# A change to a kernel

A Trainium2 kernel in raw Bass. Each change is traced through the code before it is run; then its result is given, and at the end why.

## The inputs

The reference program's inputs, by name, type and shape:

~~~text
x: float32 [4, 56, 56, 128]
L0_conv_ln1_w: float32 [128]
L0_conv_ln1_b: float32 [128]
L0_conv_w_qkv: float32 [128, 384]
L0_conv_b_qkv: float32 [384]
L0_conv_rpb: float32 [4, 49]
L0_conv_w_proj: float32 [128, 128]
L0_conv_b_proj: float32 [128]
L0_conv_ln2_w: float32 [128]
L0_conv_ln2_b: float32 [128]
L0_conv_w_fc1: float32 [128, 512]
L0_conv_b_fc1: float32 [512]
L0_conv_w_fc2: float32 [512, 128]
L0_conv_b_fc2: float32 [128]
L1_attn_Wq: float32 [128, 128]
L1_attn_bq: float32 [128]
L1_attn_Wk: float32 [128, 128]
L1_attn_bk: float32 [128]
L1_attn_Wv: float32 [128, 128]
L1_attn_bv: float32 [128]
L1_ffn_sigma: float32 [16]
L1_ffn_phi: float32 [4096, 16]
L1_ffn_M_u: float32 [4, 3, 128, 128]
L1_ffn_M_phi_plus: float32 [4, 16, 128, 128]
L1_ffn_M_phi_minus: float32 [4, 16, 128, 128]
L1_ffn_log_weights: float32 [4]
L1_ffn_gumbel: float32 [4]
~~~

## The kernel

This version passes the check below. Parts that the changes do not touch are left out, as marked.

~~~python
import concourse.bass as bass
from concourse import mybir
from concourse.alu_op_type import AluOpType as ALU
from contextlib import ExitStack
import numpy as np
F32 = mybir.dt.float32
BF16 = mybir.dt.bfloat16
I32 = mybir.dt.int32
ACT = mybir.ActivationFunctionType
NB, T, C, NH, HD = 4, 3136, 128, 4, 32
G = 98
TB = 112
NJ = 7
ROWS = NB * NJ
PW = 62
EPS = 1e-5
SC = HD ** -0.5
BIG = 1.0e30
FC, NCH, SLOTS = 28, 28, 784
TERMS = [(0, 0), (0, 1), (0, 2), (1, 0), (1, 1), (1, 2), (2, 0)]
KF = 16 * len(TERMS)
# ... lines 22 to 27 stand in the diff
    def tick(self, ins):
        self.n += 1
        ins.then_inc(self.sem, 1)
class Carver:
    def __init__(self, buf):
        self.buf, self.at = buf, 0
    def part(self, dims, parts=128):
        n = int(np.prod(dims))
        v = self.buf[0:parts, self.at:self.at + n]
        self.at += n
        if len(dims) == 2:
            return v.rearrange("p (a b) -> p a b", a=dims[0])
        if len(dims) == 3:
            return v.rearrange("p (a b c) -> p a b c", a=dims[0], b=dims[1])
        return v
def col_of(a):
    return a.rearrange("(p o) -> p o", o=1)
def row_of(a):
    return a.rearrange("(o p) -> o p", o=1).broadcast_to([128, a.shape[0]])
def spread_steps(plan, at, *events):
    plan.setdefault(at, []).extend(events)
MIDDLE = "q_mom m_mom c_mom u_mom m_norm c_norm u_norm p_mix".split()
def order_ab():
    first, rest, fill = {}, {}, {}
    def put(at, firsts="", rests="", fills="", n=0, half=0):
        for plan, kinds in ((first, firsts), (rest, rests), (fill, fills)):
            for k in kinds.split():
                spread_steps(plan, at, (k, 2 * n + half if k[2:] in ("mom", "norm") else n))
    for g in range(ROWS):
        b, i = g // NJ, g % NJ
        q0 = LEAD + NJ * (g - 2) - 2 if g > 1 else 3 * g
        put(q0, rests="q_mom", n=g)
        put(q0 + 1, rests="q_mom q_root", n=g, half=1)
        put(q0 + 2, rests="q_norm", n=g)
        put(q0 + 3, rests="q_norm", n=g, half=1)
        put(max(q0 + 4, LEAD + 3 + g if g < 3 else 0), rests="q_pre", n=g)
        put(q0 + 4, fills="q_turn", n=g)
        put(q0 + 5, firsts="q_xt", fills="q_qk", n=g)
        put(q0 + 6, firsts="q_keep", fills="q_value", n=g)
        put(q0 + 7, firsts="q_vadd", n=g)
        m0 = LEAD + NJ * g + 13
        put(m0, fills="m_proj", n=g)
# ... lines 70 to 84 left out
        a0 = LEAD + NT * b + 13 + 6 * NJ + 15
# ... lines 86 to 90 left out
        a1 = a0 + 3 + wait + (NJ, NJ, 4, 1)[b] * i
        put(a1 - (b == 3 and i > 0), rests="a_pre", n=g)
        put(a1, fills="a_apply", n=g)
        put(a1 + 1, firsts="a_add", rests="u_mom", n=g)
        put(a1 + 2, rests="u_mom u_root", n=g, half=1)
        put(a1 + 3 + wait, rests="u_norm", n=g)
        put(a1 + 4 + wait, rests="u_norm", n=g, half=1)
        if b == 0 and i in (3, 6):
            put(a1 + 5 + wait, rests="x_again", n=i // 4)
    put(LEAD + 10, rests="p_load")
    for i, at in enumerate((7, 8, 10, 11, 12, 14)):
        put(LEAD + at, rests="z_clear", n=i)
    put(LEAD + 16, rests="p_pick")
    put(LEAD + 17, rests="p_root")
    for i in range(4):
        put(LEAD + 14 + 4 * i, rests="x_load", n=i)
        put(LEAD + 56 + 4 * i, rests="x_load", n=4 + i)
    for c in range(9):
        u = LEAD + 16 + 14 * c
        for half in range(2):
            put(u + 4 * half, rests="p_fetch", n=2 * c + half)
            for i in range(2):
                put(u + 4 * half + i + 2, rests="p_mix", n=4 * c + 2 * half + i)
        put(u + 8, rests="p_sum", n=c)
        put(u + 9, fills="p_turn", n=c)
        for i in range(3):
            put(u + 10 + 2 * i, firsts="p_cast", n=3 * c + i)
        for i in range(2):
            put(u + 11 + 2 * i, firsts="p_rest", n=2 * c + i)
    p = LEAD + NT * 3 + 1
    put(p, rests="p_phi p_vload")
    for c in range(7):
        if c < 6:
            put(p + 3 + 6 * c, rests="p_vload", n=c + 1)
        for half in range(2):
            put(p + 4 + 6 * c + half, fills="p_vdft", n=2 * c + half)
        put(p + 6 + 6 * c, firsts="p_vf", n=c)
        for i in range(3):
            put(p + 7 + 6 * c + i, rests="p_cut", n=3 * c + i)
    f = LEAD + NT * 4 + 7
    put(f - 1, rests="f_rev")
    put(f - 1, rests="f_load", n=0)
    put(f - 1, rests="f_tables")
    put(f - 1, rests="f_load", n=1)
    for at, (w, i) in enumerate(SPECTRUM_ORDER):
        u = f + 1 if at < 2 else f + 3 + at // 2 if at < 60 else f + 33 + (at - 60) // 4
        if i < 2:
# ... lines 138 to 151 stand in the diff
            put(u, rests="w_load", n=x)
        if (w, i) in ((6, 5), (7, 5)):
            put(u, rests="t_load", n=w - 6)
        if w == 7 and i == 5:
            put(u, rests="u_load")
# ... lines 157 to 162 stand in the diff
    put(f + 29, rests="f_load", n=7)
    order = [("setup", 0)]
    tiles, done = NB * NT, []
    for u in range(max(max(first), max(rest), max(fill)) + 1):
        n = u - LEAD
        order += [("setup", i) for i, at in ((1, 2), (2, 6), (3, 11)) if u == at]
        tile = lambda *stages: [(k, n - lag) for lag, k in stages
                                if 0 <= n - lag < tiles and (k != "row" or (n - lag) % NJ == NJ - 1)]
        kept = tile((5, "keep"))
        order += tile((3, "inv")) + [x for x in kept if x not in done] + tile((7, "row")) + first.get(u, [])
        order += tile((4, "turn"), (3, "snorm"), (2, "prob"), (6, "out"), (3, "v_load"), (0, "scores"))
        parts = rest.get(u, [])
        gelu = [i + 1 for i, (k, _) in enumerate(parts) if k == "m_gelu"]
        if gelu and any(k == "q_norm" for k, _ in parts):
            done = tile((4, "keep"))
            parts = parts[:gelu[0]] + done + parts[gelu[0]:]
        cut = next((i + 1 for i, (k, _) in enumerate(parts) if k in MIDDLE), 0)
        order += parts[:cut] + tile((0, "smax")) + parts[cut:] + fill.get(u, [])
    return order
EMPTIED = {"q_turn": ("xtq q_xt",), "q_qk": ("q q_keep", "k q_keep"), "q_value": ("v q_vadd",), "m_proj": ("x1 m_add",),
           "m_turn": ("xtm m_xt",), "m_fc1": ("hid m_gelu", "hid m_gelu"), "m_fc1b": ("hid m_gelub", "hid m_gelub"),
           "m_fc2": ("x2 m_add2",), "m_cov": ("csum c_sum", "xta c_xt"), "a_kv": ("kvb a_kv",), "a_sum": ("kvs a_sum",),
           "a_apply": ("t2 a_add",), "p_turn": ("rest p_rest",), "p_vdft": ("vf p_vf",)}
def bank_table(order):
    at = {event: i for i, event in enumerate(order)}
    table, banks = {}, [(-1, None)] * 4
    for k, n in order:
        for f, by in enumerate(EMPTIED.get(k, ())):
            signal, event = by.split()
            if k == "p_vdft" and n % 2:
                table[k, n, f] = (table[k, n - 1, f][0], None)
                continue
            i = min(range(4), key=lambda i: banks[i][0])
            table[k, n, f] = (i, banks[i][1])
            by, done = {"m_fc1": (n, 4 * n + f + 1), "m_fc1b": (n, 4 * n + f + 3), "p_turn": (2 * n, 2 * n + 1),
                        "p_vdft": (n // 2, n // 2 + 1)}.get(k, (n, n + 1))
            banks[i] = (at[event, by], (signal, done))
    return table
class Front:
    def __init__(self, nc, ctx, D, S, chains):
        self.D, self.S = D, S
# ... lines 204 to 208 left out
        self.XR = sb("XR", [TB, 3 * NJ, 512])
# ... lines 210 to 217 left out
        self.XNu = [z.part([4, 128], TB) for _ in range(2)]
# ... lines 219 to 221 left out
        self.rs = [[z.part([4], TB) for _ in range(2)] for _ in range(4)]
        self.nb = [z.part([4], TB) for _ in range(2)]
# ... lines 224 to 256 left out
    def row(self, g):
        return self.XR[:, g % (3 * NJ), :]
    def rows(self, g):
        return self.row(g).rearrange("j (m c) -> j m c", m=4)
# ... lines 261 to 274 left out
    def tensor(self, e):
        S = self.S
        po = self.psum[6]
        for k, n in self.order:
            if k == "setup" and n == 0:
                e.wait_ge(S["d_first"], 16 * 5)
            elif k == "q_turn":
                e.wait_ge(S["xnq"], 2 * n + 2)
# ... lines 283 to 295 left out
            elif k == "scores":
                b, i, x = n // NT, n // 7 % 7, n % 7
                if x == 0:
                    e.wait_ge(S["q"], n // 7 + 1)
                    e.wait_ge(S["k"], NJ * b + min(i + 1, NJ - 1) + 1)
# ... lines 301 to 368 left out
            elif k == "a_kv":
                p = self.bank(e, k, n)
                e.wait_ge(S["csum"], NJ * n + NJ)
# ... lines 372 to 378 left out
            elif k == "a_apply":
                p = self.bank(e, k, n)
                e.wait_ge(S["xta"], n + 1)
                e.wait_ge(S["kvw"], 2 * (n // NJ) + 2)
# ... lines 383 to 408 left out
        S, D, col = self.S, self.D, self.col
# ... lines 410 to 418 left out
    def scalar(self, e):
        S, col = self.S, self.col
        for k, n in self.order:
            if k == "setup" and n == 0:
                self.load_columns(e)
                e.wait_ge(S["cleared"], 3)
                e.activation(col[0:TB, 15:16], self.XNc[0][:, 0, 128:129], ACT.Identity)
                e.wait_ge(S["d_first"], 16 * 5)
            elif k == "q_norm":
# ... lines 428 to 432 left out
                for m in (2 * h, 2 * h + 1):
                    ins = e.activation(self.XNq[g % 2][:, m, :], self.row(g)[:, 128 * m:128 * m + 128], ACT.Identity,
                                       bias=self.nb[g % 2][:, m:m + 1], scale=self.rs[0][g % 2][:, m:m + 1])
                ins.then_inc(S["xnq"], 1)
            elif k == "q_xt":
# ... lines 438 to 440 left out
                e.activation(self.XTq[n % 2], self.filled("q_turn", n)[:, 0:448], ACT.Identity, bias=col[:, 1:2],
                             scale=col[:, 0:1]).then_inc(S["xtq"], 1)
            elif k == "q_keep":
                b, i = n // NJ, n % NJ
# ... lines 445 to 450 left out
                e.activation(self.qT[b % 2][:, 448 * i:448 * i + 448].rearrange("c (x r w) -> c r x w", x=7, r=8),
                             p.rearrange("c (r x w) -> c r x w", r=8, x=7), ACT.Identity,
                             bias=col[:, 10:11], scale=-SC).then_inc(S["q"], 1)
# ... lines 454 to 459 left out
                e.activation(self.kP[b % 2][:, 3 + 8 * i:11 + 8 * i, 3:59], p.rearrange("c (r w) -> c r w", w=56),
                             ACT.Identity, bias=col[:, 3:4]).then_inc(S["k"], 1)
            elif k == "prob":
# ... lines 463 to 465 left out
                for j in range(2):
                    ins = e.activation(self.PB[n % 3][:, j, :], self.SB[n % 3][:, j, :], ACT.Exp,
                                       bias=self.mx[n % 4][:, j:j + 1], scale=-1.0,
# ... lines 469 to 477 left out
            elif k == "row":
# ... lines 479 to 484 left out
            elif k == "m_xt":
                if n == 0:
                    e.wait_ge(S["d_rest"], self.n_rest)
                e.wait_ge(S["tm"], n + 1)
                if n:
                    e.wait_ge(S["fc1"], 4 * n)
                e.activation(self.XTm, self.filled("m_turn", n)[:, 0:448], ACT.Identity, bias=col[:, 5:6],
                             scale=col[:, 4:5]).then_inc(S["xtm"], 1)
            elif k in ("m_gelu", "m_gelub"):
                if k == "m_gelu" and n >= 1:
                    e.wait_ge(S["fc2"], n)
                for f in (0, 1) if k == "m_gelu" else (2, 3):
                    e.wait_ge(S["fc1"], 4 * n + f + 1)
                    p = self.filled("m_fc1" if f < 2 else "m_fc1b", n, f % 2)
                    e.activation(self.HT[:, f, :], p[:, 0:448], ACT.Gelu, bias=col[:, 6 + f:7 + f]).then_inc(S["hid"], 1)
            elif k == "c_xt":
                e.wait_ge(S["tc"], n + 1)
                if n >= 8:
                    e.wait_ge(S["app"], n - 7)
                e.activation(self.XTa[n % 8], self.filled("m_cov", n, 1)[:, 0:448], ACT.Copy).then_inc(S["xta"], 1)
            elif k == "p_pick":
                e.wait_ge(S["pz"], 1)
                e.activation(self.tm[:, 4:8], self.tm[:, 0:4], ACT.Exp, accum_out=self.tm[:, 17:18]).then_inc(S["pexp"], 1)
            elif k == "p_cast":
                c, i = n // 3, n % 3
                wide = 512 if c < 8 else 384
                if i == 0:
                    e.wait_ge(S["mturn"], c + 1)
                else:
                    e.wait_ge(S["rest"], 2 * c + i)
                if c:
                    e.wait_ge(S[f"d_mo{i}"], 32 * c)
                src = self.filled("p_turn", c) if i == 0 else self.mr
                e.activation(self.mo[i][:, 0:wide], src[:, 0:wide], ACT.Copy).then_inc(S["cast"], 1)
            elif k == "p_root":
                for i in range(2):
                    if i == 0:
                        e.wait_ge(S["d_sg"], 16 * 4)
                    else:
                        e.wait_ge(S["root"], 1)
# ... lines 525 to 530 stand in the diff
                    e.wait_ge(S["root"], 2)
                else:
                    e.wait_ge(S["vcut"], n)
# ... lines 534 to 539 stand in the diff
        v.wait_ge(ch.sem, ch.n)
        for m in ms:
            ins = v.bn_aggr(self.mv[k][g % 2][:, m, :], self.st[:, m, :])
        ins.then_inc(self.S[f"var{k}"], 1)
        v.wait_ge(self.S[f"var{k}"], n + 1)
    def normed(self, v, k, n, x):
        g, ms = n // 2, (2 * (n % 2), 2 * (n % 2) + 1)
        if n % 2 == 0:
            v.wait_ge(self.S[f"rstd{k}"], g + 1)
        for m in ms:
            ins = v.tensor_scalar(x[:, m, 0:128], self.row(g)[:, 128 * m:128 * m + 128],
                                  self.mv[k][g % 2][:, m, 0:1], self.rs[k][g % 2][:, m:m + 1], ALU.subtract, ALU.mult)
        return ins
    def vector(self, v):
        S, ch = self.S, self.dve_steps
        for k, n in self.order:
            if k == "setup" and n == 0:
                v.wait_ge(S["cleared"], 3)
            elif k == "q_mom":
                g, h = n // 2, n % 2
                if h == 0 and g == 0:
                    v.wait_ge(S["d_xa"], 16)
                if h == 0 and g == 1:
                    v.wait_ge(S["d_xb"], 16)
                if h == 0 and g == 2:
                    v.wait_ge(S["d_xa"], 32)
                if h == 0 and g in (3, 7, 14):
                    v.wait_ge(S[f"d_x{g // NJ}"], 16 if g == 3 else 64)
                if h == 0 and g in (21, 25):
                    v.wait_ge(S["d_x3" if g == 21 else "d_xb"], 16 if g == 21 else 32)
                if h == 0 and g >= 2:
                    v.wait_ge(S["xnq"], 2 * g - 2)
                self.moments(v, 0, n)
            elif k == "q_vadd":
                if n == 0:
                    v.wait_ge(S["d_bv"], 16)
                if n >= 2:
                    v.wait_ge(S[f"d_vs{n % 2}"], 32 * (n // 2))
                v.wait_ge(S["vmm"], n + 1)
# ... lines 579 to 581 left out
            elif k == "smax":
# ... lines 583 to 589 left out
                for j in range(2):
                    ins = v.tensor_tensor_reduce(
                        out=self.SB[n % 3][:, j, :], in0=self.psum[2 + j][:, 0:140], in1=self.biasN[:, j, :],
                        scale=1.0, scalar=3.0e38, op0=ALU.add, op1=ALU.min,
# ... lines 594 to 598 left out
            elif k == "m_add":
                v.wait_ge(S["addp"], n + 1)
                v.wait_ge(S["proj"], n + 1)
                v.tensor_tensor(self.row(n), self.row(n), self.filled("m_proj", n)[0:TB, :], ALU.add).then_inc(S["x1"], 1)
# ... lines 603 to 609 left out
            elif k == "m_add2":
                v.wait_ge(S["addf"], n + 1)
                v.wait_ge(S["fc2"], n + 1)
                v.tensor_tensor(self.row(n), self.row(n), self.filled("m_fc2", n)[0:TB, :], ALU.add).then_inc(S["x2"], 1)
                v.wait_ge(S["x2"], n + 1)
            elif k == "c_norm":
                if n % 2 == 0 and n >= 4:
                    v.wait_ge(S["tc"], n // 2 - 1)
                self.normed(v, 2, n, self.XNc[n // 2 % 2]).then_inc(S["xnc"], 1)
            elif k == "c_sum":
                c, p = self.cs[n // NJ % 2][:, 0:129], self.filled("m_cov", n, 0)[:, 0:129]
                v.wait_ge(S["cov"], n + 1)
                if n % NJ == 0:
                    v.tensor_copy(c, p).then_inc(S["csum"], 1)
                else:
                    v.wait_ge(S["csum"], n)
                    v.tensor_tensor(c, c, p, ALU.add).then_inc(S["csum"], 1)
            elif k == "a_kv":
                p = self.filled(k, n)
                v.wait_ge(S["kvmm"], n + 1)
                kv, rb = self.kv, self.rowb
                if n:
                    v.wait_ge(S["app"], NJ * n)
                    v.wait_ge(S["addkv"], NJ * n)
                v.wait_ge(S["csum"], NJ * n + NJ)
                ch.tick(v.scalar_tensor_tensor(kv[:, 2, :], rb[:, 5, :], self.cs[n % 2][:, 128:129], p[:, 0:128], ALU.mult, ALU.add))
                v.scalar_tensor_tensor(kv[:, 3, :], rb[:, 5, :], float(T), p[:, 128:256], ALU.mult, ALU.add).then_inc(S["kvb"], 1)
                v.wait_ge(ch.sem, ch.n)
                v.tensor_tensor(kv[:, 2, :], kv[:, 2, :], self.wl1[:, 1, :], ALU.mult).then_inc(S["kv2"], 1)
                v.wait_ge(S["kvb"], n + 1)
                ch.tick(v.tensor_tensor(kv[:, 3, :], kv[:, 3, :], rb[:, 4, :], ALU.mult))
            elif k == "a_sum":
                p = self.filled(k, n)
                kv = self.kv
                v.wait_ge(ch.sem, ch.n)
                v.wait_ge(S["kvsum"], n + 1)
                v.tensor_tensor(kv[:, 3, :], kv[:, 3, :], p[:, 0:128], ALU.add).then_inc(S["kvs"], 1)
                v.wait_ge(S["kvs"], n + 1)
                v.tensor_tensor(kv[:, 2, :], kv[:, 3, :], self.wl1[:, 0, :], ALU.mult).then_inc(S["kvw"], 1)
                v.tensor_tensor(kv[:, 4, :], kv[:, 3, :], self.rowb[:, 3, :], ALU.mult).then_inc(S["kvw"], 1)
            elif k == "a_add":
                v.wait_ge(S["addkv"], n + 1)
# ... lines 652 to 658 stand in the diff
                self.normed(v, 3, n, self.XNu[g % 2]).then_inc(S["xnu"], 1)
            elif k == "p_pick":
                self.pick(v)
            elif k == "p_mix":
                self.mix(v, n)
            elif k == "p_sum" and n < 8:
                v.wait_ge(S["mixed"], 10 * n + 8)
                if n:
                    v.wait_ge(S["mturn"], n)
                v.tensor_tensor(self.dif, self.mp, self.mm, ALU.subtract).then_inc(S["mixed"], 1)
                v.wait_ge(S["mixed"], 10 * n + 9)
                v.tensor_tensor(self.mp, self.mp, self.mm, ALU.add).then_inc(S["mixed"], 1)
            elif k == "p_rest":
                c, i = n // 2, n % 2
                wide = 512 if c < 8 else 384
                v.wait_ge(S["cast"], 3 * c + i + 1)
                src = self.mr if i else self.filled("p_turn", c)
                v.tensor_tensor(self.mr[:, 0:wide], src[:, 0:wide], self.mo[i][:, 0:wide], ALU.subtract).then_inc(S["rest"], 1)
            elif k == "p_root":
                sg = self.sg
                for i in range(2):
                    s, r = sg[:, i:i + 1], sg[:, i + 1:i + 2]
                    v.wait_ge(S["sqrt"], i + 1)
                    ch.tick(v.tensor_scalar(sg[:, 3:4], r, 1e-30, None, ALU.max))
                    v.wait_ge(ch.sem, ch.n)
                    ch.tick(v.reciprocal(sg[:, 3:4], sg[:, 3:4]))
                    v.wait_ge(ch.sem, ch.n)
                    ch.tick(v.tensor_tensor(sg[:, 3:4], sg[:, 3:4], s, ALU.mult))
                    v.wait_ge(ch.sem, ch.n)
                    ch.tick(v.tensor_tensor(r, r, sg[:, 3:4], ALU.add))
                    v.wait_ge(ch.sem, ch.n)
                    v.tensor_scalar(r, r, 0.5, None, ALU.mult).then_inc(S["root"], 1)
            elif k in ("f_turn", "f_fold", "f_rotate"):
                self.spec.vector(v, k, n)
            elif k == "p_cut":
                c, i = n // 3, n % 3
                cs = slice(224 * c, 224 * c + 224)
                if i == 0:
                    v.wait_ge(S["vf"], c + 1)
# ... lines 698 to 707 left out
        S, ch, w, lg, tm, mk = self.S, self.dve_steps, self.D["wsel"], self.lg, self.tm, self.mk
# ... lines 709 to 720 left out
        ch.tick(v.reduce_max(tm[:, 16:17], y, mybir.AxisListType.X))
        v.wait_ge(ch.sem, ch.n)
        ch.tick(v.tensor_scalar(eq, y, tm[:, 16:17], None, ALU.is_ge))
        ch.tick(v.memset(tm[:, 20:21], 1.0))
        for i in range(4):
            v.wait_ge(ch.sem, ch.n)
            ch.tick(v.tensor_tensor(h[:, i:i + 1], eq[:, i:i + 1], tm[:, 20:21], ALU.mult))
            v.wait_ge(ch.sem, ch.n)
            ch.tick(v.tensor_tensor(tm[:, 20:21], tm[:, 20:21], h[:, i:i + 1], ALU.subtract))
        v.wait_ge(ch.sem, ch.n)
        ch.tick(v.tensor_tensor(w[:, 0:4], h, y, ALU.subtract))
        v.wait_ge(ch.sem, ch.n)
        ch.tick(v.tensor_tensor(w[:, 0:4], w[:, 0:4], y, ALU.add))
        ch.tick(v.tensor_scalar(w[:, 8:16], mk[:, 0, :], h[:, 0:1], None, ALU.mult))
        for i in range(1, 4):
            v.wait_ge(ch.sem, ch.n)
            ch.tick(v.scalar_tensor_tensor(w[:, 8:16], mk[:, i, :], h[:, i:i + 1], w[:, 8:16], ALU.mult, ALU.add))
        v.wait_ge(ch.sem, ch.n)
    def mix(self, v, n):
        S, w = self.S, self.D["wsel"]
        c, half, pair = n // 4, n // 2 % 2, n % 2
        wide = 1 if c == 8 and half else 2
        dst = (self.mp, self.mm)[half][:, 0:wide, :]
        for i in (2 * pair, 2 * pair + 1):
            ld, done = 8 * c + 4 * half + i, 10 * c + 4 * half + i
            v.wait_ge(S[f"d_ml{ld % 4}"], 16 * (ld // 4 + 1))
            if done:
                v.wait_ge(S["mixed"], done)
            if i == 0 and half == 0 and c:
                v.wait_ge(S["mturn"], c)
            src = self.ML[ld % 4][:, 0:wide, :]
            if i == 0:
                ins = v.tensor_scalar(dst, src, w[:, 0:1], None, ALU.mult)
            else:
                ins = v.scalar_tensor_tensor(dst, src, w[:, i:i + 1], dst, ALU.mult, ALU.add)
            ins.then_inc(S["mixed"], 1)
    def inverse_root(self, q, k, g):
        ch, mv, rs = self.pool_steps, self.mv[k][g % 2], self.rs[k][g % 2]
# ... lines 759 to 768 stand in the diff
            q.wait_ge(ch.sem, ch.n)
            ins = q.tensor_scalar(self.nb[g % 2], self.nb[g % 2], -1.0, None, ALU.mult)
        ins.then_inc(self.S[f"rstd{k}"], 1)
    def gpsimd(self, q):
        S, ch = self.S, self.pool_steps
        for k, n in self.order:
            if k == "setup" and n == 0:
                q.memset(self.biasN, BIG).then_inc(S["cleared"], 1)
                for i in range(2):
                    q.memset(self.XNc[i][:, :, 128:129], 1.0).then_inc(S["cleared"], 1)
                q.memset(self.PT[2], 0.0).then_inc(S["cleared"], 1)
                q.memset(self.ones, 1.0)
                ch.tick(q.memset(self.half, -0.5))
                q.wait_ge(S["d_rp"], 16)
                q.tensor_scalar(self.rp, self.rp, -1.0, None, ALU.mult).then_inc(S["cleared"], 1)
                q.memset(self.kP[0][:, :, :], 0.0).then_inc(S["kzero"], 1)
            elif k == "setup" and n == 1:
                q.wait_ge(S["d_first"], 16 * 5)
                q.tensor_scalar(self.col[:, 10:11], self.col[:, 2:3], -SC, None, ALU.mult).then_inc(S["qbias"], 1)
                for i in range(3):
                    ch.tick(q.memset(self.PN[i], 0.0))
            elif k == "setup" and n == 2:
                q.memset(self.kP[1][:, :, :], 0.0).then_inc(S["kzero"], 1)
            elif k in ("q_root", "m_root", "c_root", "u_root"):
                self.inverse_root(q, {"q_root": 0, "m_root": 1, "c_root": 2, "u_root": 3}[k], n)
            elif k == "snorm":
                q.wait_ge(S["inv"], n + 1)
                if n >= 3:
                    q.wait_ge(S["turn"], n - 2)
                r = self.mx[n % 4][:, 4:6].rearrange("p (j o) -> p j o", o=1).broadcast_to([128, 2, 140])
                if n == 0:
                    q.wait_ge(ch.sem, ch.n)
                q.tensor_tensor(self.inner(self.PN[n % 3]), self.PB[n % 3], r, ALU.mult).then_inc(S["pn"], 1)
            elif k == "q_pre":
                if n == 0:
                    q.wait_ge(S["d_rest"], self.n_rest)
                q.wait_ge(S["xnq"], 2 * n + 2)
                q.tensor_tensor(self.rows(n), self.rows(n), self.rowb[0:TB, 1:2, :].broadcast_to([TB, 4, 128]),
                                ALU.add).then_inc(S["addp"], 1)
            elif k == "m_mid":
                q.wait_ge(S["xnm"], 2 * n + 2)
                q.tensor_tensor(self.rows(n), self.rows(n), self.rowb[0:TB, 2:3, :].broadcast_to([TB, 4, 128]),
# ... lines 811 to 819 left out
            elif k == "a_ones":
                q.wait_ge(S["csum"], NJ * n + NJ)
# ... lines 822 to 824 left out
            elif k == "a_pre":
                q.wait_ge(S["xnc"], 2 * n + 2)
                q.wait_ge(S["kvw"], 2 * (n // NJ) + 2)
                q.tensor_tensor(self.rows(n), self.rows(n), self.kv[0:TB, 4:5, :].broadcast_to([TB, 4, 128]),
# ... lines 829 to 833 left out
    def load_x(self, e, b, J0, J1):
        s0 = NJ * (b % 3)
        return e.dma_start(self.XR[:, s0 + J0:s0 + J1, :].rearrange("p J (m c) -> p J m c", m=4), self.D["x"][b].rearrange(
            "r w c -> (r w) c").rearrange("(J m p) c -> p J m c", J=NJ, m=4)[:, J0:J1])
    @staticmethod
    def tokens(A, g):
        b, i = g // NJ, g % NJ
# ... lines 841 to 850 left out
    def setup(self, e, part):
        S, D = self.S, self.D
# ... lines 853 to 888 left out
        self.load_x(e, 0, 3, NJ).then_inc(S["d_x0"], 16)
    def sync(self, e):
        S, D = self.S, self.D
        for k, n in self.order:
            if k == "setup":
                self.setup(e, n)
            elif k == "q_vadd":
                b, i = n // NJ, n % NJ
# ... lines 897 to 902 left out
            elif k == "v_load":
# ... lines 904 to 908 left out
                if x == 0:
                    done = NJ * b + min(i + 1, NJ - 1) + 1
# ... lines 911 to 917 left out
            elif k == "a_add":
                e.wait_ge(S["t2"], n + 1)
                e.dma_start(self.tokens(D["T2"], n), self.rows(n)).then_inc(
                    S["d_t2a" if n < 4 else "d_t2b" if n < 7 else "d_t2" if n < 21 else "d_t2c"], 16)
            elif k == "u_norm" and n % 2:
                g = n // 2
                e.wait_ge(S["xnu"], n + 1)
                e.dma_start(self.tokens(D["Un"], g), self.XNu[g % 2]).then_inc(S[f"d_un{g % 2}"], 16)
            elif k == "x_load":
                b, i = 1 + n // 4, n % 4
                self.load_x(e, b, 2 * i, min(2 * i + 2, NJ)).then_inc(S[f"d_x{b}"], 16)
# ... lines 929 to 938 left out
            elif k == "p_fetch":
                c, half = n // 2, n % 2
                for i in range(4):
                    ld = 8 * c + 4 * half + i
                    if c < 8:
                        src = D[("M_pp", "M_pm")[half]][i, 2 * c:2 * c + 2]
                    else:
                        src = D["M_u"][i, 2 * half:min(3, 2 * half + 2)]
                    if ld >= 4:
                        was = ld - 4
                        e.wait_ge(S["mixed"], was + 1 + 2 * (was // 8))
                    e.dma_start(self.ML[ld % 4][:, 0:src.shape[0], :], src.rearrange("k d e -> d k e")).then_inc(S[f"d_ml{ld % 4}"], 16)
            elif k == "p_cast":
                c, i = n // 3, n % 3
                e.wait_ge(S["cast"], n + 1)
                if c < 8:
                    for par in range(2):
                        dst = D["Mbf"][par, i, 2 * c:2 * c + 2].rearrange("k (e d) -> e k d", d=128)
                        e.dma_start(dst, self.mo[i][:, 256 * par:256 * par + 256].rearrange("e (k d) -> e k d", k=2)
                                    ).then_inc(S[f"d_mo{i}"], 16)
                else:
                    for t in range(2):
                        wide = (2, 1)[t]
                        dst = D["MUd"][i, 2 * t:2 * t + wide].rearrange("k (e d) -> e k d", d=128)
                        e.dma_start(dst, self.mo[i][:, 256 * t:256 * t + 128 * wide].rearrange("e (k d) -> e k d", d=128)
                                    ).then_inc(S[f"d_mo{i}"], 16)
            elif k == "p_phi":
                e.wait_ge(S["scores"], 3 * NT)
                phv = D["phi"][0:3136].rearrange("(a j m) k -> j a m k", j=G, m=4)
                for a in range(8):
                    e.dma_start(self.ph[:, a, :].rearrange("j (m k) -> j m k", m=4), phv[:, a]).then_inc(S["d_phi"], 16)
            elif k == "p_vload":
                if n >= 2:
                    e.wait_ge(S["vmul"], 2 * n - 2)
                e.dma_start(self.vd[n % 2], D["c_vdft"][:, :, 224 * n:224 * n + 224]).then_inc(S[f"d_vd{n % 2}"], 16)
            elif k == "p_store":
                if n == 0:
                    e.wait_ge(S["vcut"], 7)
                i, t = n // 2, TERMS[n // 2][1]
                for q in (n % 2, n % 2 + 2):
                    e.dma_start(D["VbD"][q % 2, q // 2, i:KF:len(TERMS)].rearrange("k c x -> k (c x)"),
                                self.vp[t][16 * q:16 * q + 16, :]).then_inc(S["d_vb"], 16)
            elif k in ("f_rev", "f_tables", "f_load", "f_store"):
                self.spec.sync(e, k, n)
            elif k == "w_load":
                load_weights(e, self.D, self.S, n)
            elif k == "g_load":
                e.wait_ge(S["d_vb"], 16 * 28)
                e.wait_ge(S["d_ar"], 16 * 14)
                load_spectra(e, D, S, 0)
            elif k == "t_load":
                load_twiddles(e, D, S, n)
            elif k == "u_load":
                load_rows(e, D, S, 0)
FRONT_SIGNALS = ("""
    cleared kzero qbias scores lmax prob inv pn turn keep pv orow
    tq xnq xtq qmm q kmm k vmm v proj x1 addp xnm addf tm xtm fc1 hid fc2 x2 xnc cov tc
    csum kv1 kvmm kvb kv2 kvsum kvs kvw xta app addkv t2 xnu rstd0 rstd1 rstd2 rstd3 var0 var1 var2 var3
    pset pz pexp mixed mturn cast rest sqrt root vmul vf vcut d_sg
    d_rp d_xa d_xb d_x0 d_x1 d_x2 d_x3 d_first d_bv d_big d_rpb d_zero d_bias d_rest d_vs0 d_vs1 d_vc0 d_vc1 d_vc2 d_vc3
    d_t2 d_t2a d_t2b d_t2c d_un0 d_un1 d_pick d_phi d_ml0 d_ml1 d_ml2 d_ml3 d_mo0 d_mo1 d_mo2 d_vd0 d_vd1 d_vb d_ar
""").split()
SPECTRUM_PIECES = [(2, 3, 4, 0, 5, 1, 6, 7, 8, 9)] * (2 * NB)
SPECTRUM_ORDER = [(0, 0), (0, 1)] + [(w + (i < 2), i) for w in range(2 * NB) for i in SPECTRUM_PIECES[w]
                                     if w + (i < 2) < 2 * NB]
SPECTRUM_USE = {piece: i for i, piece in enumerate(SPECTRUM_ORDER)}
SPECTRUM_DONE = {(w, i): 8 * w + 1 + [j for j in SPECTRUM_PIECES[w] if j >= 2].index(i) for w in range(2 * NB) for i in range(2, 10)}
def load_weights(e, D, S, x):
    M = D["zone"][:, :].bitcast(BF16).rearrange("p (a x) -> p a x", a=2)
    n, part = x // 2, x % 2
    if x == 0:
        e.wait_ge(S["xnu"], 2 * ROWS)
    if x == 2:
        e.wait_ge(S["x2"], ROWS)
        for i in range(3):
            e.wait_ge(S[f"d_mo{i}"], 32 * 9)
    par, cs = n % 2, slice(8192 * (n // 2), 8192 * (n // 2) + 8192)
    for k in (range(4), range(4, 7))[part]:
        e.dma_start(M[k:KF:len(TERMS), par, cs], D["Mbf"][par, TERMS[k][0]][:, cs]).then_inc(S[f"d_m{n}"], 16)
    if part == 1:
        for r, tap in ((KF, par), (KF + 3, 2)):
            e.dma_start(M[r:r + 3, par, cs], D["MUd"][:, tap, cs]).then_inc(S[f"d_m{n}"], 16)
class Spectrum:
    def __init__(self, D, S, front):
        self.D, self.S, self.f, self.pool_steps = D, S, front, front.pool_steps
# ... lines 1024 to 1034 left out
        self.UA, self.UR, self.EV, self.OD = ([w.part([4, 256], G) for _ in range(2)] for _ in range(4))
# ... lines 1036 to 1045 left out
    def tensor(self, e, k, n):
        S = self.S
        if k == "f_turn":
            w, a = n // 2, n % 2
            if n == 0:
                e.wait_ge(S["lmax"], NB * NT)
                e.wait_ge(S["keep"], NB * NT)
                e.wait_ge(S["orow"], ROWS)
            if a == 0:
                e.wait_ge(S[f"d_u{w % 2}"], 32 * (w // 2 + 1) + 16 * (1 - w % 2))
            self.wait_slot(e, SPECTRUM_USE[w, a])
            p = self.slot(SPECTRUM_USE[w, a])
            src = (self.UR, self.UA)[a][w % 2]
# ... lines 1059 to 1085 left out
    def scalar(self, e, k, n):
        S = self.S
# ... lines 1088 to 1097 left out
        elif k == "f_part":
# ... lines 1099 to 1104 left out
            for t, src in ((self.PO, od), (self.PE, self.EV[n % 2])):
                for x in range(2):
                    for a in range(2):
                        ins = e.activation(t[:, x, a, :], src[:, 2 + a, :], ACT.Copy, scale=self.spin[:, 1 - x, a:a + 1])
                ins.then_inc(S["part"], 1)
    def vector(self, v, k, n):
        S = self.S
        if k == "f_turn":
            w, a = n // 2, n % 2
            if a == 0:
                v.wait_ge(S[f"d_u{w % 2}"], 32 * (w // 2 + 1) + 16 * (1 - w % 2))
                if w >= 2:
                    v.wait_ge(S["dft"], 8 * (w - 1))
            v.wait_ge(S["revmm"], n + 1)
            pv = self.slot(SPECTRUM_USE[w, a])[0:G, :].rearrange("p (a x) -> p a x", a=2)
            ev, od, ua, ur = (x[w % 2] for x in (self.EV, self.OD, self.UA, self.UR))
            if a == 0:
                v.tensor_tensor(ev[:, 0:2, :], ua[:, 0:2, :], pv, ALU.add)
                v.tensor_tensor(od[:, 0:2, :], ua[:, 0:2, :], pv, ALU.subtract).then_inc(S["evod"], 1)
                return
            v.tensor_tensor(ev[:, 2:4, :], ur[:, 0:2, :], pv, ALU.add)
            v.tensor_tensor(od[:, 2:4, :], pv, ur[:, 0:2, :], ALU.subtract).then_inc(S["evod"], 1)
        elif k == "f_fold":
            w, ev, od = n, self.EV[n % 2], self.OD[n % 2]
            v.wait_ge(S["evod"], 2 * w + 2)
            if w:
                v.wait_ge(S["dft"], SPECTRUM_DONE[w - 1, 5])
            v.tensor_tensor(self.fold[:, 0, 0], ev[:, 0:2, :], ev[:, 2:4, :], ALU.add)
            v.tensor_tensor(self.fold[:, 0, 1], ev[:, 0:2, :], ev[:, 2:4, :], ALU.subtract)
            v.tensor_tensor(self.fold[:, 1, 0], od[:, 0:2, :], od[:, 2:4, :], ALU.subtract)
            v.tensor_tensor(self.fold[:, 1, 1], od[:, 0:2, :], od[:, 2:4, :], ALU.add).then_inc(S["folded"], 1)
        elif k == "f_rotate":
            v.wait_ge(S["folded"], n + 1)
            for t, z, s1, op in ((self.PO, self.OD[n % 2], 1, ALU.add), (self.PE, self.EV[n % 2], 2, ALU.subtract)):
                v.wait_ge(S["part"], 2 * n + (2 if t is self.PE else 1))
                for x, s in ((1, s1), (0, 0)):
                    for a in range(2):
                        ins = v.scalar_tensor_tensor(z[:, 2 * x + a, :], z[:, a, :], self.spin[:, s, a:a + 1], t[:, x, a, :],
                                                     ALU.mult, op if s == 0 else ALU.subtract)
                ins.then_inc(S["rotated"], 1)
    def sync(self, e, k, n):
        S, D = self.S, self.D
        if k == "f_rev":
            e.wait_ge(S["d_t2"], 16 * 14)
            e.wait_ge(S["xnu"], 42)
            e.wait_ge(S["pv"], NB * NT)
# ... lines 1151 to 1169 stand in the diff
            e.dma_start(D["Ud"][:, b, 3136 * blk:3136 * blk + 3136], self.U[blk].rearrange("d s m r -> d (s m r)")
                        ).then_inc(S[f"d_ud{blk}"], 16)
SPECTRUM_SIGNALS = "d_once d_u0 d_u1 d_ud0 d_ud1 revmm evod folded part rotated dft fu".split()
def load_spectra(e, D, S, c):
    return e.dma_start(D["V"][c % 2].rearrange("k a (h x) -> k (a h) x", h=2),
                       D["VbD"][:, :, :, 2 * c:2 * c + 2, :].rearrange("a h k c x -> k (a h) (c x)")).then_inc(S[f"d_v{c % 2}"], 16)
def load_rows(e, D, S, c):
    if c in (0, 14):
        e.wait_ge(S["d_ud0" if c == 0 else "d_ud1"], 16 * NB)
    if c >= 2:
        e.wait_ge(S["u7"], 2 if c == 2 else c + 1)
    e.dma_start(D["UL1" if c == 1 else "UL"].rearrange("d b s x -> d b (s x)"), D["Ud"][:, :, FC * 8 * c:FC * 8 * c + FC * 8]
                ).then_inc(S["d_once" if c == 1 else "d_ul"], 16)
def load_twiddles(e, D, S, c):
    return e.dma_start(D["TW"][c % 2].rearrange("p a s -> p (a s)"), row_of(D["c_tw"][c].rearrange("a s -> (a s)"))
                       ).then_inc(S[f"d_tw{c % 2}"], 16)
class Filters:
    STAGES = 2 * NCH
    def __init__(self, nc, ctx, D, S, chains):
        self.D, self.S, self.pool_steps = D, S, chains["pool"]
        sb = lambda name, shape, dt=F32: ctx.enter_context(nc.sbuf_tensor(name, shape, dt))
        self.banks = D["banks"]
        self.M = D["zone"][:, :].bitcast(BF16)[0:KT].rearrange("p (a e d) -> p a e d", a=2, e=128)
        self.Gm = sb("Gm", [128, 2, 224, 64])
        self.V, self.TW, self.UL = D["V"], D["TW"], D["UL"]
        self.U7 = [sb(f"U7{i}", [128, FC, 56]) for i in range(3)]
        self.YS = sb("YS", [128, 14, 128])
        D["UL1"] = self.YS.rearrange("p a x -> p (a x)")[:, 0:NB * FC * 8].rearrange("d (b s x) -> d b s x", b=NB, s=FC)
    @staticmethod
    def order():
        out = [("load", 0, 0), ("load", 1, 0), ("load", 2, 0)] + [("filter", 0, i) for i in range(32)]
        last = Filters.STAGES - 1
        for s in range(last + 1):
            P = s // 4
            if s % 4 == 0 and P + 1 < NCH // 2:
                out += [("v_load", P + 1, 0), ("load", 2 * P + 3, 0)]
            if s % 4 == 3 and 2 * P + 4 < NCH:
                out.append(("load", 2 * P + 4, 0))
# ... lines 1208 to 1221 left out
        S = self.S
# ... lines 1223 to 1276 left out
        S = self.S
# ... lines 1278 to 1289 left out
        S = self.S
# ... lines 1291 to 1295 left out
        S, D = self.S, self.D
# ... lines 1297 to 1309 left out
        S, ch = self.S, self.pool_steps
# ... lines 1311 to 1337 left out
        S, D = self.S, self.D
# ... lines 1339 to 1393 left out
class Inverse:
    def __init__(self, nc, ctx, D, S, chains):
        self.D, self.S, self.steps = D, S, chains["dve"]
# ... lines 1397 to 1413 left out
    def wait_bank(self, e, kind, t):
        i = INVERSE_USES.index((kind, t)) - 8
        if i >= 0:
            k, u = INVERSE_USES[i]
            name, n = {"two": ("half", u + 1), "four": ("gh", u + 1), "odd": ("rows", 2 * u + 1), "mirror": ("rows", 2 * u + 2),
# ... lines 1419 to 1437 left out
        S = self.S
# ... lines 1439 to 1470 left out
        S = self.S
# ... lines 1472 to 1477 left out
        S = self.S
# ... lines 1479 to 1491 left out
        ins = v.tensor_tensor(yc[:, k, hs], yl[:, :, 0, :, k], yl[:, :, 1, :, 1 - k], op)
# ... lines 1493 to 1498 left out
    def vector(self, v):
        S, w, ch = self.S, self.D["wsel"], self.steps
# ... lines 1501 to 1506 left out
        for t in range(17):
# ... lines 1508 to 1522 left out
            if t < 16:
# ... lines 1524 to 1529 left out
                v.tensor_tensor(sc[:, 0], self.bank("odd", t), self.GH[:, 0, :], ALU.add).then_inc(S["rows"], 1)
                v.wait_ge(S["idft"], INVERSE_DONE["mirror", t])
                v.wait_ge(S["gh"], t + 1)
                v.tensor_tensor(sc[:, 1], self.bank("mirror", t), self.GH[:, 1, :], ALU.add).then_inc(S["rows"], 1)
                v.wait_ge(S["rows"], 2 * t + 2)
# ... lines 1535 to 1550 left out
    def sync(self, e):
        S, D = self.S, self.D
        for n in range(8):
# ... lines 1554 to 1561 left out
            for name, count, rows in ((("turned", 4 * n + 4, slice(0, 4)),) if n < 7 else
# ... lines 1563 to 1565 left out
                for k in range(2):
                    e.dma_start(out_rows(self.out, n, k)[:, rows], self.RN[n % 2][:, k, rows]).then_inc(S[f"d_o{n % 2}"], 16)
        e.wait_ge(S["d_o0"], 32 * 4)
        e.wait_ge(S["d_o1"], 32 * 3 + 96)
INVERSE_SIGNALS = "yc idft half gh rows tdif tmm turned kept d_rn0 d_rn1 d_o0 d_o1".split()
# ... lines 1571 to 1575 left out
        S = {n: ctx.enter_context(nc.semaphore(n)) for n in names}
# ... lines 1577 to 1689 left out
~~~

## The check

Each version is built for the chip and then run in the instruction-level simulator with its race detector on. The run must end, and the outputs must be finite and agree with the reference within bounds. A version can fail by a data race, a semaphore race, a deadlock, NaN or inf, wrong values, a read of memory that it has not written, or a refusal by the build. The simulator fills memory that was never written with NaN and refuses most reads of bytes that still belong to an earlier tile. The race detector takes semaphore waits and drains, with what follows from them, as order. Queue order serves between TensorE's matmuls and transposes, except in the row-tile case below; on another engine it does not order a compute instruction's write after an earlier compute instruction's read, whatever the distance. It also counts as data races, when nothing orders them, two engines on one PSUM bank and 32-partition quadrant, reads included; two matmuls from different row tiles of one tiling mode into one bank and quadrant; and two Pool instructions in which different Q7 cores both read or both write the same 16 partitions, the cores being counted from each operand's start partition. A wait on an engine's compute instruction covers its earlier compute instructions. Most reads of SBUF or PSUM bytes last written under another tensor's name are refused, padding included.

## Change 1, to the kernel above

~~~diff
--- before.py
+++ after.py
@@ -22,6 +22,7 @@
 KT = KF + 6
 NT = 49
 LEAD = 11
+LATE = 3 * NJ
 class Chain:
     def __init__(self, sem):
         self.sem, self.n = sem, 0
@@ -138,14 +139,15 @@
             put(u, rests="" if w else "f_turn", firsts="f_turn" if w else "", n=2 * w + i)
             if i == 1:
                 if w == 0:
-                    put(u, rests="f_fold f_part")
-                    put(u + 1, rests="f_rotate")
+                    put(u, rests="f_fold")
                 if w + 2 < 6:
                     put(u, rests="f_load", n=w + 2)
         else:
             put(u, rests="f_dft", n=8 * w + i - 2)
             if w + 1 < 2 * NB:
                 put(u, rests={7: "f_fold", 8: "f_part", 9: "f_rotate"}.get(i, ""), n=w + 1)
+            if w == 0:
+                put(u, rests={3: "f_part", 5: "f_rotate"}.get(i, ""))
         if w % 2 and i in (5, 9):
             put(u, rests="f_store", n=w - 1 + (i == 9))
         for x in {(5, 5): (1,), (5, 9): (4, 5)}.get((w, i), ()):
@@ -157,6 +159,8 @@
     for i in range(14):
         put(f + 8 + i, rests="p_store", n=i)
     put(f + 24, rests="g_load")
+    put(f + 25, rests="f_early", n=6)
+    put(f + 27, rests="f_early", n=7)
     put(f + 28, rests="f_load", n=6)
     for x, at in ((2, 13), (3, 16), (6, 19), (7, 22), (0, 29)):
         put(f + at, rests="w_load", n=x)
@@ -525,6 +529,16 @@
                     e.activation(self.sg[:, i + 1:i + 2], self.sg[:, i:i + 1], ACT.Sqrt).then_inc(S["sqrt"], 1)
             elif k in ("f_dft", "f_part"):
                 self.spec.scalar(e, k, n)
+            elif k == "u_norm" and n >= 2 * LATE:
+                g, h = n // 2, n % 2
+                if h == 0:
+                    e.wait_ge(S["rstd3"], g + 1)
+                    e.wait_ge(S["xnu"], 2 * g)
+                    e.wait_ge(S[f"d_un{g % 2}"], 16 * (g // 2))
+                for m in (2 * h, 2 * h + 1):
+                    ins = e.activation(self.XNu[g % 2][:, m, :], self.row(g)[:, 128 * m:128 * m + 128], ACT.Identity,
+                                       bias=self.nb[g % 2][:, m:m + 1], scale=self.rs[3][g % 2][:, m:m + 1])
+                ins.then_inc(S["xnu"], 1)
             elif k == "p_vf":
                 e.wait_ge(S["vmul"], 2 * n + 2)
                 if n == 0:
@@ -534,6 +548,8 @@
                 e.activation(self.vf, self.filled("p_vdft", 2 * n)[0:64, 0:224], ACT.Copy, scale=self.sg[0:64, 2:3]).then_inc(S["vf"], 1)
     def moments(self, v, k, n):
         ch, g, ms = self.dve_steps, n // 2, (2 * (n % 2), 2 * (n % 2) + 1)
+        if k == 3 and g >= LATE + 2 and n % 2 == 0:
+            v.wait_ge(self.S["rstd3"], g - 1)
         for m in ms:
             ins = v.bn_stats(self.st[:, m, :], self.row(g)[:, 128 * m:128 * m + 128])
         ch.tick(ins)
@@ -652,7 +668,7 @@
                 v.wait_ge(S["app"], n + 1)
                 v.tensor_tensor(self.row(n), self.row(n), self.filled("a_apply", n)[0:TB, :], ALU.add).then_inc(S["t2"], 1)
                 v.wait_ge(S["t2"], n + 1)
-            elif k == "u_norm":
+            elif k == "u_norm" and n < 2 * LATE:
                 g = n // 2
                 if n % 2 == 0 and g >= 2:
                     v.wait_ge(S[f"d_un{g % 2}"], 16 * (g // 2))
@@ -759,10 +775,14 @@
         q.wait_ge(self.S[f"var{k}"], 2 * g + 2)
         if k == 0 and g >= 2:
             q.wait_ge(self.S["xnq"], 2 * g - 2)
+        late = k == 3 and g >= LATE
+        if late:
+            q.wait_ge(self.S["xnq"], 2 * ROWS)
+            q.wait_ge(self.S["xnu"], 2 * g - 2)
         ch.tick(q.tensor_scalar(rs, mv[:, :, 1], EPS, None, ALU.add))
         q.wait_ge(ch.sem, ch.n)
         ins = q.tensor_tensor(rs, rs, self.half[0:TB, :], ALU.pow)
-        if k == 0:
+        if k == 0 or late:
             ch.tick(ins)
             q.wait_ge(ch.sem, ch.n)
             ch.tick(q.tensor_tensor(self.nb[g % 2], mv[:, :, 0], rs, ALU.mult))
@@ -1151,19 +1171,21 @@
             e.dma_start(self.rev[:, :], D["c_rev"]).then_inc(S["d_u0"], 16)
         elif k == "f_tables":
             e.dma_start(self.F, D["c_fwd"]).then_inc(S["d_once"], 16)
-        elif k == "f_load":
+        elif k in ("f_load", "f_early"):
             b, mp = n // 2, n % 2
             rows = lambda x: D["Un"][b, 392 * x:392 * x + 392, 256 * mp:256 * mp + 256].rearrange("(a p) x -> p a x", p=G)
             if n == 0:
                 e.wait_ge(S["d_un0"], 16 * 11)
                 e.wait_ge(S["d_un1"], 16 * 10)
             if n == 6:
-                e.wait_ge(S["d_un0"], 16 * 14)
-                e.wait_ge(S["d_un1"], 16 * 14)
+                e.wait_ge(S["d_un0"], 16 * (13 if k == "f_early" else 14))
+                e.wait_ge(S["d_un1"], 16 * (12 if k == "f_early" else 14))
             if n >= 2:
                 e.wait_ge(S["evod"], 2 * (n - 2) + 2)
-            e.dma_start(self.UA[n % 2], rows(0)).then_inc(S[f"d_u{n % 2}"], 16)
-            e.dma_start(self.UR[n % 2], rows(1)).then_inc(S[f"d_u{n % 2}"], 16)
+            if n < 6 or k == "f_early":
+                e.dma_start(self.UA[n % 2], rows(0)).then_inc(S[f"d_u{n % 2}"], 16)
+            if k == "f_load":
+                e.dma_start(self.UR[n % 2], rows(1)).then_inc(S[f"d_u{n % 2}"], 16)
         elif k == "f_store":
             b, blk = n // 2, n % 2
             e.wait_ge(S["fu"], 16 * b + 8 + 4 * blk + 4)
~~~

### Trace

1. Hunks in the diff's order.
 - `LATE = 3 * NJ` is 21.
 - `order_ab`: for w=0, `f_part` and `f_rotate` move from beside `f_fold` to pieces 3 and 5 (EV/OD[0], PO, PE).
 - `order_ab`: new events `f_early` n=6 at f+25 and n=7 at f+27.
 - `scalar`: new `u_norm` branch for n>=42 (reads XR row, `rs[3]`, `nb`; writes XNu; increments `xnu`).
 - `moments`: new wait on `rstd3` for g>=23.
 - `vector`: `u_norm` only for n<42.
 - `inverse_root`: for k=3, g>=21, waits on `xnq` and `xnu`, then computes `nb`.
 - `Spectrum.sync`: the load is split. `f_early` loads UA, `f_load` loads UR, and UA only when n<6. The `d_un` thresholds for `f_early` are 13 and 12.

2. Move of `f_part`/`f_rotate`. Positions follow SPECTRUM_ORDER: (0,3) is index 3, so u=f+4; (0,5) is index 6, so f+6; (0,6) is index 8, so f+7. Does anything of w=1 overtake? `f_turn` (1,0) and (1,1) are at f+5 and f+6, and write EV/OD[1], a different buffer from EV/OD[0]. `f_fold` of w=1 is at index 9, f+7, after rotate 0 at f+6; `f_part` of w=1 is at index 10, f+8. Counter order for `part` and `rotated` is kept. `f_rotate` still waits `folded` n+1 and `part`, so its in-place write of z follows the fold's reads. Which pieces wait for `rotated` is in left-out tensor lines. The wait `SPECTRUM_DONE[w - 1, 5]` before the next fold suggests that pieces 2 to 5 use the fold buffer; nothing printed contradicts the move.

3. Scalar `u_norm`, ordering of `xnu`. Vector makes increments 1 to 42 (g=0..20). Scalar at g=21 executes `e.wait_ge(S["xnu"], 2 * g)`, that is 42, before its first activation. So a wait for 42 in `f_rev` can only be met by Vector's increments. For g=24 the wait is 48, Scalar's own earlier work; for g=27 it is 54, and the final count is 56, which `load_weights` expects. No mixed meeting of increments.

4. Is XNu overwritten while a store reads it? Scalar at g=21 waits `d_un1` for 16*10, which is the stores of g=1,3,..,19. At g=27 it waits 16*13 on `d_un1`, through g=25. This is the old guard, moved to the engine that now writes. Row g was written by `a_add`; `rstd3` g+1 follows `var3`, which follows Vector's wait on `t2`. Closed by the chain `rstd3` <- `var3` <- `t2`.

5. Reuse of `nb` and `rs[3]`. Pool at g=21 waits `xnq` 56, so all `q_norm` reads of `nb` are over, and `xnu` 40, so Vector's use of `rs[3][1]` at g=19 is over. At g=24 it waits `xnu` 46, which is g=22's second half, the previous user of slot 0. Formula: nb = -(mean*rs), and Scalar computes x*rs+nb, equal to (x-mean)*rs. Each Pool step is ticked and waited on before the next reads it. The [P,1] bias and scale operands are the same form as in `q_norm`, and the Trainium skill's page on ScalarE allows per-partition pointers for both.

6. `mv[3]` loses Vector as a reader for late rows. Vector's `bn_aggr` at g=23 would overwrite `mv[3][1]` that Pool reads at g=21. The new wait is `rstd3 >= g - 1` = 22, the increment at the end of root 21, after the `nb` multiply. For g=21 and 22 the prior readers are g=19 and 20, where Vector itself waited on `rstd3` and its own reads are covered by the `ch.sem` wait after `bn_stats`. Closed.

7. Does this new cycle of waits go backward in the order? For b=3, a1 = 231+wait+i, with the value of `wait` left out. Root g waits for `u_norm` g-2, whose events are put by an earlier trip of the loop. Mom g waits for root g-2, likewise earlier. With wait=0, root 23 is at 235 and the second half of `u_norm` 21 at 235, put first. No cycle appears.

8. The thresholds of the early load. UA takes Un rows 0..391. If each row g stores 112 of the 784 Un rows (`tokens` is left out), these come from g=21,22,23 and part of 24. Store 24 is the 13th on `d_un0` and store 23 the 12th on `d_un1`, so 13 and 12 fit. Could store 25 fill in for 23 on `d_un1`? Store 25 follows `xnu` 52, and Scalar reached that only after waiting `d_un1` 192. Unambiguous. The `evod` waits 10 and 12 cover the last readers of UA[0] (w=4) and UA[1] (w=5).

9. Who executes `f_early`? The queue walks `self.order` in `Front.sync`. The only printed call into `Spectrum.sync` is
 `elif k in ("f_rev", "f_tables", "f_load", "f_store"):` followed by `self.spec.sync(e, k, n)`.
 That tuple does not hold "f_early", and no hunk touches that line. Could a hunk have been missed by counting? The `inverse_root` hunk starts at offset +16 (759 to 775) and adds four lines net; the next hunk is at 1151 to 1171, offset +20. A replaced line between them would need its own hunk, and none is given. The left-out lines belong to the version before the change, in which the name `f_early` does not exist. So events ("f_early", 6) and ("f_early", 7) match no branch of `Front.sync` and emit nothing.

10. The consequence, counted. `f_load` n=6 now fails `if n < 6 or k == "f_early"`, so it issues only the UR load. `d_u0` receives 16 from `f_rev`, 32 each from n=0, 2 and 4, and 16 from n=6: 16+96+16 = 128. Tensor's `f_turn` at w=6, a=0 waits `32 * (6 // 2 + 1) + 16 * (1 - 0)` = 128+16 = 144. Vector's `f_turn` at w=6 waits the same 144. `d_u1` gets 96+16 = 112 against 32*4 = 128 for w=7. Nothing later on the printed path increments `d_u0`; the only increments are in `Spectrum.sync`.

11. Could wrong values come first instead? UA[0] would still hold w=4's data, but Tensor does not reach the read: the wait of 144 stands in front of it. Tensor stops at f+30, Vector stops at its own wait, and Scalar and Sync then wait on work that does not come. No step before this showed a race or an illegal operand.

12. Ranking. The missing dispatch of `f_early` is certain on every schedule: `d_u0` ends at 128 where 144 is required. The norm move to Scalar closes on `xnu`, `rstd3` and `d_un`, and the threshold split would be sound if it were issued. The forecast is a hang at the w=6 `f_turn` wait.

Verdict before the run: it deadlocks (chance of passing: 4 in 100).

### Result

The version deadlocked.

~~~text
DeadlockException: Deadlock detected!
simulate(): machine quiescent with 10 timeline(s) still parked — deadlock:
  Core 0: DVE is stuck at I-14583 (EventSemaphore, just before kernel.py:1142): d_u0 (Sem209) is 128 and must be >= 144. Everything found on this core that adds to it has run; SP I-17319 (DMACopy, kernel.py:1188) is the last in program order.
  Core 0: PE is stuck at I-7497 (EventSemaphore, just before kernel.py:1080): d_u0 (Sem209) is 128 and must be >= 144. Everything found on this core that adds to it has run; SP I-17319 (DMACopy, kernel.py:1188) is the last in program order.
  Core 0: PL is stuck at I-38571 (EventSemaphore, just before kernel.py:1339): d_ul (Sem234) is 0 and must be >= 16. SP I-17350 (DMACopy, kernel.py:1203) would add 16, but comes 19 instructions after I-17328, where SP is stuck; 26 more instructions would add to it.
  Core 0: SP is stuck at I-17328 (DMACopy, kernel.py:1192): fu (Sem219) is 42 and must be >= 44. ACT I-10171 (Activation, kernel.py:1117) would add 1, but ACT is stuck at it; 21 more instructions would add to it.
  Core 0: ACT is stuck at I-10171 (Activation, kernel.py:1117): dft (Sem218) is 42 and must be >= 43. PE I-75
~~~

## Trying a fix

Step 9 found this fault: `Front.sync` never dispatches `f_early`. Step 10's arithmetic is the message's: DVE and PE park with `d_u0` at 128 against 144, 16 short, the unissued `UA` load. The same line also starves `d_u1`, 112 against 128.

~~~diff
--- before.py
+++ after.py
@@ -999,5 +999,5 @@
                     e.dma_start(D["VbD"][q % 2, q // 2, i:KF:len(TERMS)].rearrange("k c x -> k (c x)"),
                                 self.vp[t][16 * q:16 * q + 16, :]).then_inc(S["d_vb"], 16)
-            elif k in ("f_rev", "f_tables", "f_load", "f_store"):
+            elif k in ("f_rev", "f_tables", "f_load", "f_early", "f_store"):
                 self.spec.sync(e, k, n)
             elif k == "w_load":
~~~

With both early loads issued, `d_u0` reaches 144 and `d_u1` 128. The new risk is Sync blocking early: its waits need `evod` 10 and 12, due by f+21 and f+26, before the loads at f+25 and f+27. With `wait` likely 0 for b == 3, store 24 precedes f+25. The row split rests on the left-out `tokens`, and a race hidden behind the hang remains possible, but steps 3 to 6 and 8 hold. Chance of passing: 88 in 100.

The patched version passed the check.

The run confirms the dispatch fault and shows no second one behind it; the patched version was not run on a chip. The patch cures the fault: the missing `UA` copies are issued, so data arrives as well as the count. It adds no wait beyond those that the change wrote for `f_early`, which now run on Sync, and gives up no part of the change. A separate `f_early` branch in `Front.sync` would also do. The forecast's value of `wait` was a guess at left-out lines.

## Why change 1 failed

An event in the order does work only where a queue's walk matches its name; an unmatched one emits nothing and raises no error. The rule comes from the chain of branches in `Front.sync`. Before the change, the listed kind `f_load` issued both `UA` and `UR`, so every load and its increment were issued. A chip would hang too (not run): the Trainium skill's page on debugging hangs names unsatisfiable semaphore waits as a cause.

The trace in hindsight. The trace's forecast was right, and steps 9 and 10 decided it. One slip in step 1: "move from beside `f_fold`" fits only `f_part`; `f_rotate` stood one step later, at `put(u + 1, rests="f_rotate")`. Nothing rested on it. Step 7 took `wait` as 0, step 8 assumed the left-out `tokens`, and step 2 left the tensor readers of the fold unseen. The patched version keeps these parts and passed in the simulator, which settles them for the check only.

To carry over. When a change adds a new event kind to a schedule, check that each queue meant to run it dispatches it at every level down to the handler. Where the change also moves a DMA out of an old kind, recount the semaphore that the DMA increments against its waits.
